# A change to a kernel

A Trainium2 kernel in raw Bass. Each change is traced through the code before it is run; then its result is given, and at the end why.

## The inputs

From the reference program:

~~~python
kernel_name = 'mk_dlrm_tower_d1_rec_r8_a581c6'
~~~

The reference program's inputs, by name, type and shape:

~~~text
r_dense_features: float32 [2048, 128]
ids: int32 [2048, 26]
tbl_0: float32 [1250, 128]
tbl_1: float32 [125000, 128]
tbl_2: float32 [12500, 128]
tbl_3: float32 [1250, 128]
tbl_4: float32 [1000, 128]
tbl_5: float32 [1250, 128]
tbl_6: float32 [1250, 128]
tbl_7: float32 [12500, 128]
tbl_8: float32 [1250, 128]
tbl_9: float32 [1000, 128]
tbl_10: float32 [1250, 128]
tbl_11: float32 [1000, 128]
tbl_12: float32 [1000, 128]
tbl_13: float32 [12500, 128]
tbl_14: float32 [1000, 128]
tbl_15: float32 [1250, 128]
tbl_16: float32 [1250, 128]
tbl_17: float32 [12500, 128]
tbl_18: float32 [12500, 128]
tbl_19: float32 [1250, 128]
tbl_20: float32 [1000, 128]
tbl_21: float32 [1000, 128]
tbl_22: float32 [1250, 128]
tbl_23: float32 [12500, 128]
tbl_24: float32 [12500, 128]
tbl_25: float32 [1000, 128]
W_top1: float32 [607, 512]
b_top1: float32 [512]
W_top2: float32 [512, 256]
b_top2: float32 [256]
W_top3: float32 [256, 1]
~~~

## The kernel

This version passes the check below. Lines that stand in the diff are not repeated here, as marked.

~~~python
from contextlib import ExitStack
import concourse.bass as bass
from concourse import mybir
BATCH, DIM = 2048, 128
ROWS = (1250, 125000, 12500, 1250, 1000, 1250, 1250, 12500, 1250, 1000, 1250, 1000, 1000, 12500, 1000, 1250,
        1250, 12500, 12500, 1250, 1000, 1000, 1250, 12500, 12500, 1000)
FIELDS = len(ROWS)
SHORT, LONG = 1000, 1250
LONGS = [f for f in range(FIELDS) if ROWS[f] == LONG][:2]
ONE_HOT = [f for f in range(FIELDS) if ROWS[f] == SHORT] + LONGS
GATHERED = [f for f in range(FIELDS) if f not in ONE_HOT]
PART_ROWS = 125
EVEN_ROWS = PART_ROWS // 16 * 16
VECTORS = FIELDS + 1
DENSE = VECTORS - 1
PAIRS = VECTORS * (VECTORS - 1) // 2
DELTAS = VECTORS // 2
TILE = 128
TILES = 2
CHUNK = TILES * TILE
CHUNKS = BATCH // CHUNK
# ... lines 22 to 40 stand in the diff
HOT_PAIRS = HOT // PAIR
PARTS = [ROWS[ONE_HOT[PAIR * j]] // PART_ROWS for j in range(HOT_PAIRS)]
FIRST_PART = [PAIR * sum(PARTS[:j]) for j in range(HOT_PAIRS + 1)]
FIRST_MASK = [sum(PARTS[:j]) for j in range(HOT_PAIRS + 1)]
MASKS = FIRST_MASK[-1]
MASK_RING = 6
ID_RING = 3
KINDS = [ROWS[SHORT_] // PART_ROWS for SHORT_ in (ONE_HOT[0], ONE_HOT[-1])]
HIDDEN1, HIDDEN2 = 512, 256
PAIR_TILES = 3
PAIR_ROWS = PAIRS // PAIR_TILES
KTILES = PAIR_TILES + 1
MTILES1, MTILES2 = HIDDEN1 // 128, HIDDEN2 // 128
WRAP = VECTORS + DELTAS - 1
SLOT = QUADS * CHUNK_GROUPS
SLOTS = VECTORS * WRAP + (VECTORS + 1) * (VECTORS - 1) + 1
FIRST_SLOT = VECTORS * (WRAP - DELTAS)
SCRATCH_DMAS = 2 * QUADS
def tile_batch(b):
    return range(b * BATCH_VECTORS, min((b + 1) * BATCH_VECTORS, TILE_ROWS))
def batch_of_row(g):
    return g // TILE_ROWS * TILE_BATCHES + g % TILE_ROWS // BATCH_VECTORS
def part_of(h, k):
    j, m = divmod(h, PAIR)
    return FIRST_PART[j] + m * PARTS[j] + k
def build(nc, dense, ids, ids_of_field, tables, w1, b1, w2, b2, w3, out):
    fp32, fp32r, int32 = mybir.dt.float32, mybir.dt.float32r, mybir.dt.int32
    ALU, ACT = mybir.AluOpType, mybir.ActivationFunctionType
    scratch = [nc.dram_tensor(f"scratch{n}", (SLOTS, QUADS, CHUNK_GROUPS), fp32, kind="Internal").ap()
               for n in range(2)]
    with ExitStack() as ctx:
        def sb(name, shape, dt=fp32):
            return ctx.enter_context(nc.sbuf_tensor(name, shape, dt))
        def ps(name, shape):
            return ctx.enter_context(nc.psum_tensor(name, shape, fp32))
        def sem(name):
            return ctx.enter_context(nc.semaphore(name))
        identity = sb("identity", [128, 128])
        row_of_int = sb("row_of_int", [128, len(KINDS)], int32)
        row_of = sb("row_of", [128, len(KINDS)])
        ids_sb = sb("ids_sb", [TILE, ALL_TILES, FIELDS], int32)
        hot_ids = sb("hot_ids", [128, ID_RING, PAIR * CHUNK], int32)
        masks = sb("masks", [PART_ROWS, MASK_RING, PAIR * CHUNK], fp32r)
        high = sb("high", [PART_ROWS, FIRST_PART[-1], DIM], fp32r)
        low = sb("low", [PART_ROWS, FIRST_PART[-1], DIM], fp32r)
        rows = sb("rows", [TILE, RING, DIM])
# ... lines 87 to 93 stand in the diff
        b1_sb = sb("b1_sb", [128, MTILES1])
        b2_sb = sb("b2_sb", [128, MTILES2])
        hidden1 = sb("hidden1", [128, MTILES1, CHUNK])
# ... lines 97 to 118 stand in the diff
        table_loaded = [sem(f"table_loaded{n}") for n in range(HOT)]
        weights_loaded = sem("weights_loaded")
# ... lines 121 to 127 stand in the diff
        mask_made = sem("mask_made")
# ... lines 129 to 134 stand in the diff
        step_kept = sem("step_kept")
        scratch_written = sem("scratch_written")
        pairs_loaded = sem("pairs_loaded")
        first_ready = sem("first_ready")
        first_kept = sem("first_kept")
        second_ready = sem("second_ready")
        second_kept = sem("second_kept")
        y_ready = sem("y_ready")
        y_kept = sem("y_kept")
        out_written = sem("out_written")
        WEIGHTS = 7
        CONSTANTS = 4
        def of_tile(t):
            return t % TILE_SLOTS * TILE
        def of_chunk(c, v, count):
            first, second = of_tile(TILES * c), of_tile(TILES * c + 1)
            whole = vectors[:, first:first + 1, v:v + 1]
            return bass.AP(whole.tensor, whole.offset,
                           [list(whole.ap[0]), [1, count], [(second - first) * VECTORS, TILES], [VECTORS, TILE]])
        block = ctx.enter_context(nc.Block())
        @block.sync
        def _(sp):
            def load_ids(n, tiles):
                sp.dma_start(ids_sb[:, tiles, :],
                             ids[tiles.start * TILE:tiles.stop * TILE, :].rearrange("(t p) f -> p t f", p=TILE))\
# ... lines 160 to 168 stand in the diff
                        .then_inc(table_loaded[h], 16)
            def load_hot_ids(c, j):
                n = c * HOT_PAIRS + j
                if c >= CHUNKS:
                    return
                if n >= ID_RING:
                    c_, j_ = divmod(n - ID_RING, HOT_PAIRS)
                    sp.wait_ge(mask_made, c_ * MASKS + FIRST_MASK[j_ + 1])
                sp.dma_start(hot_ids[:, n % ID_RING, :],
                             ids_of_field[c:c + 1, j * PAIR * CHUNK:(j + 1) * PAIR * CHUNK]
                             .broadcast_to([128, PAIR * CHUNK])).then_inc(hot_ids_loaded[n % ID_RING], 16)
            def load_dense(c):
# ... lines 181 to 197 stand in the diff
                    ):
                        height, width = rows_[1] - rows_[0], columns[1] - columns[0]
                        into = bass.AP(scratch[c % 2].tensor, slot * SLOT + q * CHUNK_GROUPS,
                                       [[(VECTORS + 1) * SLOT, height], [VECTORS * SLOT, width], [1, CHUNK_GROUPS]])
                        sp.dma_start(into, products[block_row + rows_[0]:block_row + rows_[1],
# ... lines 203 to 218 stand in the diff
            load_ids(0, slice(0, TILES))
            load_hot_ids(0, 0)
            load_table(0)
            load_table(1)
            load_ids(1, slice(TILES, ALL_TILES))
            load_hot_ids(0, 1)
            load_table(2)
            load_table(3)
            load_hot_ids(0, 2)
            load_table(4)
            load_table(5)
            load_dense(0)
            for h in range(6, HOT):
# ... lines 232 to 238 stand in the diff
                (w1_again, w1[PAIRS + DIM:PAIRS + 2 * DIM, :]),
                (w2_sb[:, :, :], w2.rearrange("(k p) n -> p k n", p=128)),
                (w3_sb[:, :], w3),
                (b1_sb[:, :], b1),
                (b2_sb[:, :], b2),
            ):
                sp.dma_start(into, source).then_inc(weights_loaded, 16)
            load_dense(1)
            load_hot_ids(1, 0)
            load_hot_ids(1, 1)
            load_hot_ids(1, 2)
            def chunk(i):
                write_products(i - 1)
                load_hot_ids(i, 3)
                load_hot_ids(i, 4)
                load_pairs(i - 1)
                load_hot_ids(i + 1, 0)
# ... lines 256 to 266 stand in the diff
        def _(pool):
            nc.gpsimd.memset(identity[:, :], 0.0).then_inc(constants_made, 1)
            for n, parts in enumerate(KINDS):
                nc.gpsimd.iota(row_of_int[:, n:n + 1], pattern=[[1, 1]], base=0, channel_multiplier=parts)\
                    .then_inc(constants_made, 1)
            pool.wait_ge(constants_made, CONSTANTS - 1)
            nc.gpsimd.affine_select(out=identity[:, :], in_=identity[:, :], compare_op=ALU.not_equal, fill=1.0,
                                    base=0, pattern=[[-1, 128]], channel_multiplier=1).then_inc(constants_made, 1)
            def gather(tile, b):
                last = tile * TILE_ROWS + tile_batch(b)[-1]
                if last >= RING:
                    pool.wait_ge(batch_ready, batch_of_row(last - RING) + 1)
                for v in tile_batch(b):
                    f = GATHERED[v]
                    pool.indirect_dma_start(
                        rows[:, (tile * TILE_ROWS + v) % RING, :], None, tables[f][:, :],
                        bass.IndirectOffsetOnAxis(ap=ids_sb[:, tile, f:f + 1], axis=0),
                    ).then_inc(rows_loaded[tile % TILES * TILE_BATCHES + b], 16)
            for tile in range(ALL_TILES):
                if tile == 0:
                    pool.wait_ge(ids_loaded[0], 16)
                if tile == TILES:
                    pool.wait_ge(ids_loaded[1], 16)
                for b in range(TILE_BATCHES):
                    gather(tile, b)
        @block.tensor
        def _(pe):
            def turn(t, b):
                if t >= ALL_TILES:
                    return
                n = t * TILE_BATCHES + b
                batch = tile_batch(b)
                pe.wait_ge(rows_loaded[t % TILES * TILE_BATCHES + b], (t // TILES + 1) * 16 * len(batch))
                if n >= 2:
                    pe.wait_ge(batch_kept, n - 1)
                for m, v in enumerate(batch):
                    last = nc.tensor.transpose(moved[:, n % 2, m * TILE:(m + 1) * TILE],
                                               rows[:, (t * TILE_ROWS + v) % RING, :], identity[:, :])
                last.then_inc(batch_ready, 1)
            def look_up(c, j):
                n = c * HOT_PAIRS + j
                if n >= 2:
                    pe.wait_ge(pair_kept, n - 1)
                if c == 0:
                    pe.wait_ge(low_made, PAIR * (j + 1))
                for k in range(PARTS[j]):
                    mask = c * MASKS + FIRST_MASK[j] + k
                    pe.wait_ge(mask_made, mask + 1)
                    for m in range(PAIR):
                        for part in (high, low):
                            last = nc.tensor.matmul(found[:, n % 2, m, :], part[:, part_of(j * PAIR + m, k), :],
                                                    masks[:, mask % MASK_RING, m * CHUNK:(m + 1) * CHUNK],
                                                    start=(part is high and m == 0 and k == 0),
                                                    stop=(part is low and m == PAIR - 1 and k == PARTS[j] - 1))
# ... lines 321 to 419 stand in the diff
                dve.wait_ge(high_made, h + 1)
# ... lines 421 to 433 stand in the diff
                    kind = KINDS.index(PARTS[j])
# ... lines 435 to 448 stand in the diff
                dve.wait_ge(dense_loaded[c % 2], 16 * (c // 2 + 1))
# ... lines 450 to 493 stand in the diff
                n = t * TILE_BATCHES + b
# ... lines 495 to 501 stand in the diff
                nc.scalar.activation(
                    vectors[:, at:at + TILE, batch[0]:batch[-1] + 1].rearrange("d s v -> d v s"),
                    moved[:, n % 2, 0:len(batch) * TILE].rearrange("d (v s) -> d v s", s=TILE), ACT.Copy)\
                    .then_inc(batch_kept, 1)
            def keep_step(c, s):
# ... lines 507 to 595 stand in the diff
        for b in range(a + 1, VECTORS):
            at[a, b] = DIM + len(at)
    reference = [f + 1 for f in GATHERED + ONE_HOT] + [0]
    order = []
    for delta in range(DELTAS, 0, -1):
        for i in range(VECTORS):
            a, b = reference[i], reference[(i + delta) % VECTORS]
            order.append(at[min(a, b), max(a, b)])
    return order + list(range(DIM)) + list(range(DIM + PAIRS, DIM + PAIRS + DIM))
def kernel(**inputs):
    import numpy as _np
    import concourse.bacc as _bacc
    from concourse import mybir as _mybir
    from concourse.bass_utils import run_bass_kernel_spmd as _run
    nc = _bacc.Bacc("TRN2", target_bir_lowering=False, num_devices=1)
    arrays = {}
    def declare(name, a):
        arrays[f"in_{name}_dram"] = _np.ascontiguousarray(a)
        return nc.dram_tensor(f"in_{name}_dram", a.shape, _mybir.dt.from_np(a.dtype), kind="ExternalInput").ap()
    def chunk_by_chunk(a):
        return a.reshape(CHUNKS, CHUNK, -1).transpose(0, 2, 1)
    dense = declare("dense", chunk_by_chunk(_np.asarray(inputs["r_dense_features"])).reshape(CHUNKS * DIM, CHUNK))
    ids = declare("ids", inputs["ids"])
    ids_of_field = declare("ids_of_field",
                           chunk_by_chunk(_np.asarray(inputs["ids"])[:, ONE_HOT]).reshape(CHUNKS, -1))
    tables = [declare(f"tbl_{f}", inputs[f"tbl_{f}"]) for f in range(FIELDS)]
    w1 = declare("w1", _np.asarray(inputs["W_top1"])[_w1_order()])
    def columns(name):
        return declare(name, _np.asarray(inputs[name]).reshape(-1, 128).T)
    rest = [columns("b_top1"), declare("W_top2", inputs["W_top2"]), columns("b_top2"), columns("W_top3")]
    out = nc.dram_tensor("out_0_dram", (BATCH, 1), _mybir.dt.float32, kind="ExternalOutput").ap()
    build(nc, dense, ids, ids_of_field, tables, w1, *rest, out)
    r = _run(nc, [arrays], core_ids=[0])
    return r.results[0]["out_0_dram"]
~~~

## The check

Each version is built for the chip and then run in the instruction-level simulator with its race detector on. The run must end, and the outputs must be finite and agree with the reference within bounds. A version can fail by a data race, a semaphore race, a deadlock, NaN or inf, wrong values, a read of memory that it has not written, or a refusal by the build. The simulator fills memory that was never written with NaN and refuses most reads of bytes that still belong to an earlier tile.

## Change 1, to the kernel above

~~~diff
--- before.py
+++ after.py
@@ -22,19 +22,17 @@
 ALL_TILES = CHUNKS * TILES
 BANK = 512
 QUADS = 4
-COUPLE = 2
-PRODUCT = COUPLE * VECTORS
-HALF_ARRAY = 64
-PRODUCT_ROWS = HALF_ARRAY + PRODUCT
+PRODUCT = QUADS * VECTORS
 CHUNK_GROUPS = CHUNK // QUADS
-STEP_GROUPS = 8
+STEP_GROUPS = BANK // PRODUCT
+STEP_BANKS = 3
 TILE_STEPS = TILE // QUADS // STEP_GROUPS
 CHUNK_STEPS = TILES * TILE_STEPS
 BATCH_VECTORS = BANK // TILE
 TILE_ROWS = len(GATHERED)
 TILE_BATCHES = -(-TILE_ROWS // BATCH_VECTORS)
 CHUNK_BATCHES = TILES * TILE_BATCHES
-RING = 28
+RING = 16
 TILE_SLOTS = 3
 PAIR = BANK // CHUNK
 HOT = len(ONE_HOT)
@@ -87,7 +85,7 @@
         vectors = sb("vectors", [DIM, TILE_SLOTS * TILE, VECTORS])
         products = sb("products", [128, PRODUCT, CHUNK_GROUPS])
         dense_sb = sb("dense_sb", [DIM, 2, CHUNK])
-        features = sb("features", [128, PAIR_TILES, CHUNK])
+        features = sb("features", [128, KTILES, CHUNK])
         w1_sb = sb("w1_sb", [128, KTILES, HIDDEN1])
         w2_sb = sb("w2_sb", [128, MTILES1, HIDDEN2])
         w3_sb = sb("w3_sb", [128, MTILES2])
@@ -97,22 +95,18 @@
         hidden2 = sb("hidden2", [128, MTILES2, CHUNK])
         y_sb = hidden2[0:1, 1, :]
         w1_again = hidden2[:, :, :].rearrange("p m n -> p (m n)")
-        spare = (vectors[:, 2 * TILE:3 * TILE, :].rearrange("p s v -> p (s v)"),
-                 products[:, :, :].rearrange("p x g -> p (x g)"),
-                 w1_sb[:, :, :].rearrange("p k n -> p (k n)"))
-        SPARE_TABLES = ((0, 1, 2), (3, 4, 5), (6, 7))
-        SPARE_AGAIN = ((8, 9),)
+        spare = ((vectors[:, 2 * TILE:3 * TILE, :].rearrange("p s v -> p (s v)"), (0, 1, 8)),
+                 (products[:, :, :].rearrange("p x g -> p (x g)"), (2, 3, 4, 5, 6, 7)),
+                 (w1_sb[:, :, :].rearrange("p k n -> p (k n)"), (9,)))
         def stage(h):
-            for waves in (SPARE_TABLES, SPARE_AGAIN):
-                for place, hs in zip(spare, waves):
-                    if h in hs:
-                        size = PARTS[h // PAIR] * DIM
-                        at = hs.index(h) * size
-                        return place[:, at:at + size].rearrange("p (k d) -> p k d", d=DIM)
+            for place, hs in spare:
+                if h in hs:
+                    at = sum(PARTS[before // PAIR] for before in hs[:hs.index(h)]) * DIM
+                    return place[:, at:at + PARTS[h // PAIR] * DIM].rearrange("p (k d) -> p k d", d=DIM)
         moved = ps("moved", [128, 2, BANK])
-        gram = ps("gram", [128, 2, BANK])
+        gram = ps("gram", [128, STEP_BANKS, BANK])
         found = ps("found", [128, 2, PAIR, CHUNK])
-        mlp = ps("mlp", [128, MTILES1, CHUNK])
+        mlp = ps("mlp", [128, 2, CHUNK])
         ids_loaded = [sem(f"ids_loaded{n}") for n in range(2)]
         hot_ids_loaded = [sem(f"hot_ids_loaded{n}") for n in range(ID_RING)]
         dense_loaded = [sem(f"dense_loaded{n}") for n in range(2)]
@@ -121,7 +115,6 @@
         constants_made = sem("constants_made")
         rows_loaded = [sem(f"rows_loaded{b}") for b in range(CHUNK_BATCHES)]
         rows_numbered = sem("rows_numbered")
-        gram_cleared = sem("gram_cleared")
         high_made = sem("high_made")
         low_made = sem("low_made")
         weights_summed = sem("weights_summed")
@@ -129,6 +122,7 @@
         mask_used = sem("mask_used")
         pair_kept = sem("pair_kept")
         dense_placed = sem("dense_placed")
+        dense_kept = sem("dense_kept")
         batch_ready = sem("batch_ready")
         batch_kept = sem("batch_kept")
         step_ready = sem("step_ready")
@@ -160,9 +154,6 @@
                     .then_inc(ids_loaded[n], 16)
             def load_table(h):
                 table, parts = tables[ONE_HOT[h]], PARTS[h // PAIR]
-                for hs, before in zip(SPARE_AGAIN, SPARE_TABLES):
-                    if h == hs[0]:
-                        sp.wait_ge(low_made, before[-1] + 1)
                 for p in (slice(0, EVEN_ROWS), slice(EVEN_ROWS, PART_ROWS)):
                     sp.dma_start(stage(h)[p, :, :],
                                  table[p.start * parts:p.stop * parts, :].rearrange("(p k) d -> p k d", k=parts))\
@@ -181,17 +172,14 @@
                 if c >= CHUNKS:
                     return
                 if c >= 2:
-                    sp.wait_ge(first_ready, 2 * (c - 1))
+                    sp.wait_ge(dense_kept, c - 1)
                 sp.dma_start(dense_sb[:, c % 2, :], dense[c * DIM:(c + 1) * DIM, :]).then_inc(dense_loaded[c % 2], 16)
             def write_products(c):
-                if not 0 <= c < CHUNKS:
-                    return
                 sp.wait_ge(step_kept, (c + 1) * CHUNK_STEPS)
                 if c >= 2:
                     sp.wait_ge(pairs_loaded, 16 * (c - 1))
                 for q in range(QUADS):
-                    couple, s = divmod(q, COUPLE)
-                    block_row, block_column = HALF_ARRAY * couple + VECTORS * s, VECTORS * (COUPLE - 1 - s)
+                    block_row, block_column = VECTORS * q, VECTORS * (QUADS - 1 - q)
                     for rows_, columns, slot in (
                         ((0, VECTORS - 1), (0, VECTORS - 1), VECTORS * (WRAP - VECTORS + 1)),
                         ((DELTAS + 1, VECTORS), (VECTORS - DELTAS, VECTORS), (VECTORS + 1) * (DELTAS + 1)),
@@ -203,16 +191,14 @@
                                                     block_column + columns[0]:block_column + columns[1], :])\
                             .then_inc(scratch_written, 16)
             def load_pairs(c):
-                if not 0 <= c < CHUNKS:
-                    return
                 sp.wait_ge(scratch_written, 16 * SCRATCH_DMAS * (c + 1))
                 if c:
-                    sp.wait_ge(first_ready, 2 * c)
-                sp.dma_start(features[0:PAIR_ROWS, :, :],
+                    sp.wait_ge(first_ready, MTILES1 * c)
+                sp.dma_start(features[0:PAIR_ROWS, 0:PAIR_TILES, :],
                              scratch[c % 2][FIRST_SLOT:FIRST_SLOT + PAIRS, :, :]
                              .rearrange("(k p) q g -> p k (q g)", p=PAIR_ROWS)).then_inc(pairs_loaded, 16)
             def store_y(c):
-                if not 0 <= c < CHUNKS:
+                if c < 0:
                     return
                 sp.wait_ge(y_kept, c + 1)
                 sp.dma_start(out[c * CHUNK:(c + 1) * CHUNK, :].rearrange("b o -> o b"), y_sb).then_inc(out_written, 16)
@@ -232,7 +218,7 @@
                 load_table(h)
             load_hot_ids(0, 3)
             load_hot_ids(0, 4)
-            sp.wait_ge(low_made, SPARE_TABLES[-1][-1] + 1)
+            sp.wait_ge(low_made, HOT)
             for into, source in (
                 (w1_sb[0:PAIR_ROWS, 0:PAIR_TILES, :], w1[0:PAIRS, :].rearrange("(k p) n -> p k n", p=PAIR_ROWS)),
                 (w1_sb[:, PAIR_TILES, :], w1[PAIRS:PAIRS + DIM, :]),
@@ -256,11 +242,12 @@
                 load_hot_ids(i + 1, 1)
                 load_dense(i + 1)
                 load_hot_ids(i + 1, 2)
-                store_y(i - 1)
+                store_y(i - 2)
             for i in range(1, CHUNKS):
                 chunk(i)
             write_products(CHUNKS - 1)
             load_pairs(CHUNKS - 1)
+            store_y(CHUNKS - 2)
             store_y(CHUNKS - 1)
             sp.wait_ge(out_written, 16 * CHUNKS)
         @block.gpsimd
@@ -321,99 +308,139 @@
                     last.then_inc(mask_used, 1)
             def multiply(c, s):
                 n = c * CHUNK_STEPS + s
-                if n == 0:
-                    pe.wait_ge(gram_cleared, 1)
                 if s == 0:
                     pe.wait_ge(batch_kept, c * CHUNK_BATCHES + TILE_BATCHES)
                     pe.wait_ge(pair_kept, (c + 1) * HOT_PAIRS)
                     pe.wait_ge(dense_placed, c + 1)
                 if s == TILE_STEPS:
                     pe.wait_ge(batch_kept, (c + 1) * CHUNK_BATCHES)
-                if n >= 2:
-                    pe.wait_ge(step_kept, n - 1)
+                if n >= STEP_BANKS:
+                    pe.wait_ge(step_kept, n + 1 - STEP_BANKS)
                 t, of_step = divmod(s, TILE_STEPS)
                 for g in range(STEP_GROUPS):
                     at = of_tile(c * TILES + t) + (of_step * STEP_GROUPS + g) * QUADS
-                    for couple in range(QUADS // COUPLE):
-                        two = vectors[:, at + couple * COUPLE:at + (couple + 1) * COUPLE, :]\
-                            .rearrange("d s v -> d (s v)")
-                        to = couple * HALF_ARRAY
-                        last = nc.tensor.matmul(gram[to:to + PRODUCT, n % 2, g * PRODUCT:(g + 1) * PRODUCT],
-                                                two, two, start=True, stop=True, tile_position=(0, to))
+                    four = vectors[:, at:at + QUADS, :].rearrange("d s v -> d (s v)")
+                    last = nc.tensor.matmul(gram[0:PRODUCT, n % STEP_BANKS, g * PRODUCT:(g + 1) * PRODUCT],
+                                            four, four, start=True, stop=True)
                 last.then_inc(step_ready, 1)
-            def first_layer(c, half):
+            def first_layer(c, m):
                 if c < 0:
                     return
-                if half == 0:
+                if m == 0:
                     pe.wait_ge(pairs_loaded, 16 * (c + 1))
-                    pe.wait_ge(dense_loaded[c % 2], 16 * (c // 2 + 1))
+                    pe.wait_ge(dense_kept, c + 1)
                     if c == 0:
                         pe.wait_ge(weights_summed, 1)
                     else:
-                        pe.wait_ge(second_kept, c)
+                        pe.wait_ge(second_kept, MTILES2 * c)
                         pe.wait_ge(y_kept, c)
-                for m in range(2 * half, 2 * half + 2):
-                    for k in range(KTILES):
-                        if k < PAIR_TILES:
-                            height, by = PAIR_ROWS, features[0:PAIR_ROWS, k, :]
-                        else:
-                            height, by = DIM, dense_sb[:, c % 2, :].rearrange("d (g q) -> d q g", q=QUADS)
-                        last = nc.tensor.matmul(mlp[:, m, :], w1_sb[0:height, k, m * 128:(m + 1) * 128], by,
-                                                start=(k == 0), stop=(k == KTILES - 1))
+                if m >= 2:
+                    pe.wait_ge(first_kept, MTILES1 * c + m - 1)
+                for k in range(KTILES):
+                    height = PAIR_ROWS if k < PAIR_TILES else DIM
+                    last = nc.tensor.matmul(mlp[:, m % 2, :], w1_sb[0:height, k, m * 128:(m + 1) * 128],
+                                            features[0:height, k, :], start=(k == 0), stop=(k == KTILES - 1))
                 last.then_inc(first_ready, 1)
-            def second_layer(c):
+            def second_layer(c, m):
                 if c < 0:
                     return
-                pe.wait_ge(first_kept, 2 * c + 2)
-                for m in range(MTILES2):
-                    for k in range(MTILES1):
-                        last = nc.tensor.matmul(mlp[:, m, :], w2_sb[:, k, m * 128:(m + 1) * 128], hidden1[:, k, :],
-                                                start=(k == 0), stop=(k == MTILES1 - 1))
+                if m == 0:
+                    pe.wait_ge(first_kept, MTILES1 * (c + 1))
+                for k in range(MTILES1):
+                    last = nc.tensor.matmul(mlp[:, m, :], w2_sb[:, k, m * 128:(m + 1) * 128], hidden1[:, k, :],
+                                            start=(k == 0), stop=(k == MTILES1 - 1))
                 last.then_inc(second_ready, 1)
             def last_layer(c):
                 if c < 0:
                     return
-                pe.wait_ge(second_kept, c + 1)
+                pe.wait_ge(second_kept, MTILES2 * (c + 1))
                 for m in range(MTILES2):
-                    last = nc.tensor.matmul(mlp[0:1, 2, :], w3_sb[:, m:m + 1], hidden2[:, m, :],
+                    last = nc.tensor.matmul(mlp[0:1, 0, :], w3_sb[:, m:m + 1], hidden2[:, m, :],
                                             start=(m == 0), stop=(m == MTILES2 - 1))
                 last.then_inc(y_ready, 1)
+            def first_chunk():
+                turn(0, 0)
+                look_up(0, 0)
+                turn(0, 1)
+                look_up(0, 1)
+                turn(0, 2)
+                look_up(0, 2)
+                turn(0, 3)
+                look_up(0, 3)
+                turn(1, 0)
+                look_up(0, 4)
+                turn(1, 1)
+                multiply(0, 0)
+                multiply(0, 1)
+                multiply(0, 2)
+                turn(1, 2)
+                multiply(0, 3)
+                multiply(0, 4)
+                multiply(0, 5)
+                turn(1, 3)
+                multiply(0, 6)
+                multiply(0, 7)
+                multiply(0, 8)
+                turn(2, 0)
+                multiply(0, 9)
+                multiply(0, 10)
+                turn(2, 1)
+                multiply(0, 11)
+                multiply(0, 12)
+                turn(2, 2)
+                multiply(0, 13)
+                multiply(0, 14)
+                turn(2, 3)
+                multiply(0, 15)
             def chunk(i):
                 a_next, b_now = TILES * (i + 1), TILES * i + 1
+                c = i - 1 if i < CHUNKS - 1 else -1
                 look_up(i, 0)
                 turn(b_now, 0)
+                last_layer(i - 2)
                 look_up(i, 1)
                 turn(b_now, 1)
                 look_up(i, 2)
                 turn(b_now, 2)
                 look_up(i, 3)
                 turn(b_now, 3)
-                first_layer(i - 1, 0)
                 look_up(i, 4)
-                turn(a_next, 0)
-                first_layer(i - 1, 1)
-                turn(a_next, 1)
-                second_layer(i - 1)
-                turn(a_next, 2)
+                first_layer(c, 0)
                 multiply(i, 0)
                 multiply(i, 1)
-                last_layer(i - 1)
+                turn(a_next, 0)
+                first_layer(c, 1)
                 multiply(i, 2)
                 multiply(i, 3)
-                turn(a_next, 3)
+                first_layer(c, 2)
                 multiply(i, 4)
                 multiply(i, 5)
+                turn(a_next, 1)
+                first_layer(c, 3)
                 multiply(i, 6)
                 multiply(i, 7)
+                multiply(i, 8)
+                second_layer(c, 0)
+                multiply(i, 9)
+                multiply(i, 10)
+                turn(a_next, 2)
+                second_layer(c, 1)
+                multiply(i, 11)
+                multiply(i, 12)
+                turn(a_next, 3)
+                multiply(i, 13)
+                multiply(i, 14)
+                multiply(i, 15)
             pe.wait_ge(constants_made, CONSTANTS)
-            for b in range(TILE_BATCHES):
-                turn(0, b)
-            for i in range(CHUNKS):
+            first_chunk()
+            for i in range(1, CHUNKS):
                 chunk(i)
-            first_layer(CHUNKS - 1, 0)
-            first_layer(CHUNKS - 1, 1)
-            second_layer(CHUNKS - 1)
-            last_layer(CHUNKS - 1)
+            for c in (CHUNKS - 2, CHUNKS - 1):
+                for m in range(MTILES1):
+                    first_layer(c, m)
+                for m in range(MTILES2):
+                    second_layer(c, m)
+                last_layer(c)
         @block.vector
         def _(dve):
             def split(h):
@@ -421,13 +448,10 @@
                 p = slice(part_of(h, 0), part_of(h, PARTS[h // PAIR]))
                 nc.vector.tensor_tensor(low[:, p, :], stage(h)[0:PART_ROWS, :, :], high[:, p, :].bitcast(fp32),
                                         ALU.subtract).then_inc(low_made, 1)
-            def make_masks(c, j, ks):
-                if c >= CHUNKS:
-                    return
+            def make_masks(c, j):
                 n = c * HOT_PAIRS + j
-                if ks.start == 0:
-                    dve.wait_ge(hot_ids_loaded[n % ID_RING], 16 * (n // ID_RING + 1))
-                for k in ks:
+                dve.wait_ge(hot_ids_loaded[n % ID_RING], 16 * (n // ID_RING + 1))
+                for k in range(PARTS[j]):
                     mask = c * MASKS + FIRST_MASK[j] + k
                     if mask >= MASK_RING:
                         dve.wait_ge(mask_used, mask + 1 - MASK_RING)
@@ -435,14 +459,6 @@
                     nc.vector.tensor_scalar(masks[:, mask % MASK_RING, :], hot_ids[0:PART_ROWS, n % ID_RING, :],
                                             row_of[0:PART_ROWS, kind:kind + 1], float(k),
                                             ALU.subtract, ALU.is_equal).then_inc(mask_made, 1)
-            def keep_pair(c, j):
-                n = c * HOT_PAIRS + j
-                if j == 0 and c >= 1:
-                    dve.wait_ge(step_ready, c * CHUNK_STEPS)
-                dve.wait_ge(mask_used, c * MASKS + FIRST_MASK[j + 1])
-                nc.vector.tensor_copy(of_chunk(c, TILE_ROWS + j * PAIR, PAIR),
-                                      found[:, n % 2, :, :].rearrange("d v (t s) -> d v t s", t=TILES))\
-                    .then_inc(pair_kept, 1)
             def place_dense(c):
                 if c >= 1:
                     dve.wait_ge(step_ready, c * CHUNK_STEPS)
@@ -450,44 +466,46 @@
                 nc.vector.tensor_copy(of_chunk(c, DENSE, 1),
                                       dense_sb[:, c % 2, :].rearrange("d (v t s) -> d v t s", v=1, t=TILES))\
                     .then_inc(dense_placed, 1)
-            def chunk(i):
-                for j in range(HOT_PAIRS):
-                    ahead = 2 if i or j else 0
-                    if i == 0:
-                        split(PAIR * j)
-                        split(PAIR * j + 1)
-                        if j:
-                            make_masks(i, j, range(0, 2))
-                            keep_pair(i, j - 1)
-                            make_masks(i, j, range(2, PARTS[j]))
-                        else:
-                            make_masks(i, j, range(0, PARTS[j]))
-                    else:
-                        make_masks(i, j, range(0, 2))
-                        if j:
-                            keep_pair(i, j - 1)
-                        else:
-                            keep_pair(i - 1, HOT_PAIRS - 1)
-                        make_masks(i, j, range(2, PARTS[j]))
-                    if j == 1:
-                        place_dense(i)
+            def keep_dense(c):
+                if c:
+                    dve.wait_ge(first_ready, MTILES1 * c)
+                dve.wait_ge(dense_loaded[c % 2], 16 * (c // 2 + 1))
+                nc.vector.tensor_copy(features[:, PAIR_TILES, :].rearrange("d (q g) -> d q g", q=QUADS),
+                                      dense_sb[:, c % 2, :].rearrange("d (g q) -> d q g", q=QUADS))\
+                    .then_inc(dense_kept, 1)
             dve.wait_ge(constants_made, CONSTANTS)
             nc.vector.tensor_copy(row_of[:, :], row_of_int[:, :]).then_inc(rows_numbered, 1)
-            nc.vector.memset(gram[0:HALF_ARRAY, :, :], 0.0).then_inc(gram_cleared, 1)
             dve.wait_ge(rows_numbered, 1)
-            for i in range(CHUNKS):
-                chunk(i)
-                if i == 0:
-                    dve.wait_ge(weights_loaded, 16 * WEIGHTS)
-                    nc.vector.tensor_tensor(w1_sb[:, PAIR_TILES, :], w1_sb[:, PAIR_TILES, :], w1_again[:, :],
-                                            ALU.add).then_inc(weights_summed, 1)
-            keep_pair(CHUNKS - 1, HOT_PAIRS - 1)
+            for j in range(HOT_PAIRS):
+                split(PAIR * j)
+                split(PAIR * j + 1)
+                make_masks(0, j)
+            place_dense(0)
+            dve.wait_ge(weights_loaded, 16 * WEIGHTS)
+            nc.vector.tensor_tensor(w1_sb[:, PAIR_TILES, :], w1_sb[:, PAIR_TILES, :], w1_again[:, :],
+                                    ALU.add).then_inc(weights_summed, 1)
+            for i in range(1, CHUNKS):
+                make_masks(i, 0)
+                place_dense(i)
+                make_masks(i, 1)
+                keep_dense(i - 1)
+                for j in range(2, HOT_PAIRS):
+                    make_masks(i, j)
+            keep_dense(CHUNKS - 1)
         @block.scalar
         def _(act):
             def round_table(h):
                 act.wait_ge(table_loaded[h], 32)
                 p = slice(part_of(h, 0), part_of(h, PARTS[h // PAIR]))
                 nc.scalar.activation(high[:, p, :], stage(h)[0:PART_ROWS, :, :], ACT.Copy).then_inc(high_made, 1)
+            def keep_pair(c, j):
+                n = c * HOT_PAIRS + j
+                if j == 0 and c >= 1:
+                    act.wait_ge(step_ready, c * CHUNK_STEPS)
+                act.wait_ge(mask_used, c * MASKS + FIRST_MASK[j + 1])
+                nc.scalar.activation(of_chunk(c, TILE_ROWS + j * PAIR, PAIR),
+                                     found[:, n % 2, :, :].rearrange("d v (t s) -> d v t s", t=TILES), ACT.Copy)\
+                    .then_inc(pair_kept, 1)
             def keep_batch(t, b):
                 if t >= ALL_TILES:
                     return
@@ -495,7 +513,7 @@
                 batch = tile_batch(b)
                 at = of_tile(t)
                 if b == 0 and t == TILE_SLOTS - 1:
-                    act.wait_ge(low_made, SPARE_AGAIN[0][-1] + 1)
+                    act.wait_ge(low_made, HOT)
                 if b == 0 and t >= TILE_SLOTS:
                     act.wait_ge(step_ready, (t - TILE_SLOTS + 1) * TILE_STEPS)
                 act.wait_ge(batch_ready, n + 1)
@@ -507,89 +525,134 @@
                 n = c * CHUNK_STEPS + s
                 first = s * STEP_GROUPS
                 if n == 0:
-                    act.wait_ge(low_made, SPARE_TABLES[1][-1] + 1)
+                    act.wait_ge(low_made, HOT)
                 if s == 0 and c:
                     act.wait_ge(scratch_written, 16 * SCRATCH_DMAS * c)
                 act.wait_ge(step_ready, n + 1)
                 nc.scalar.activation(
-                    products[0:PRODUCT_ROWS, ::-1, first:first + STEP_GROUPS].rearrange("p x g -> p g x"),
-                    gram[0:PRODUCT_ROWS, n % 2, 0:STEP_GROUPS * PRODUCT].rearrange("p (g x) -> p g x", g=STEP_GROUPS),
+                    products[0:PRODUCT, ::-1, first:first + STEP_GROUPS].rearrange("p x g -> p g x"),
+                    gram[0:PRODUCT, n % STEP_BANKS, 0:STEP_GROUPS * PRODUCT]
+                    .rearrange("p (g x) -> p g x", g=STEP_GROUPS),
                     ACT.Copy).then_inc(step_kept, 1)
-            def keep_first(c, half):
+            def keep_first(c, m):
                 if c < 0:
                     return
-                if half == 0 and c:
-                    act.wait_ge(second_ready, c)
-                act.wait_ge(first_ready, 2 * c + half + 1)
-                for m in range(2 * half, 2 * half + 2):
-                    last = nc.scalar.activation(hidden1[:, m, :], mlp[:, m, :], ACT.Relu, bias=b1_sb[:, m:m + 1])
-                last.then_inc(first_kept, 1)
-            def keep_second(c):
+                if m == 0 and c:
+                    act.wait_ge(second_ready, MTILES2 * c)
+                act.wait_ge(first_ready, MTILES1 * c + m + 1)
+                nc.scalar.activation(hidden1[:, m, :], mlp[:, m % 2, :], ACT.Relu, bias=b1_sb[:, m:m + 1])\
+                    .then_inc(first_kept, 1)
+            def keep_second(c, m):
                 if c < 0:
                     return
-                if c == 0:
-                    act.wait_ge(weights_summed, 1)
-                else:
-                    act.wait_ge(out_written, 16 * c)
-                act.wait_ge(second_ready, c + 1)
-                for m in range(MTILES2):
-                    last = nc.scalar.activation(hidden2[:, m, :], mlp[:, m, :], ACT.Relu, bias=b2_sb[:, m:m + 1])
-                last.then_inc(second_kept, 1)
+                if m == 0:
+                    if c == 0:
+                        act.wait_ge(weights_summed, 1)
+                    else:
+                        act.wait_ge(out_written, 16 * c)
+                act.wait_ge(second_ready, MTILES2 * c + m + 1)
+                nc.scalar.activation(hidden2[:, m, :], mlp[:, m, :], ACT.Relu, bias=b2_sb[:, m:m + 1])\
+                    .then_inc(second_kept, 1)
             def keep_y(c):
                 if c < 0:
                     return
                 act.wait_ge(y_ready, c + 1)
                 nc.scalar.activation(
                     y_sb.rearrange("o (g q) -> o q g", q=QUADS),
-                    mlp[0:1, 2, :].rearrange("o (q g) -> o q g", q=QUADS), ACT.Copy).then_inc(y_kept, 1)
+                    mlp[0:1, 0, :].rearrange("o (q g) -> o q g", q=QUADS), ACT.Copy).then_inc(y_kept, 1)
+            def first_chunk():
+                round_table(0)
+                keep_batch(0, 0)
+                round_table(1)
+                round_table(2)
+                keep_batch(0, 1)
+                round_table(3)
+                keep_pair(0, 0)
+                round_table(4)
+                keep_batch(0, 2)
+                round_table(5)
+                keep_pair(0, 1)
+                round_table(6)
+                keep_batch(0, 3)
+                round_table(7)
+                keep_pair(0, 2)
+                round_table(8)
+                keep_batch(1, 0)
+                round_table(9)
+                keep_pair(0, 3)
+                keep_batch(1, 1)
+                keep_pair(0, 4)
+                keep_step(0, 0)
+                keep_step(0, 1)
+                keep_step(0, 2)
+                keep_batch(1, 2)
+                keep_step(0, 3)
+                keep_step(0, 4)
+                keep_step(0, 5)
+                keep_batch(1, 3)
+                keep_step(0, 6)
+                keep_step(0, 7)
+                keep_step(0, 8)
+                keep_batch(2, 0)
+                keep_step(0, 9)
+                keep_step(0, 10)
+                keep_batch(2, 1)
+                keep_step(0, 11)
+                keep_step(0, 12)
+                keep_batch(2, 2)
+                keep_step(0, 13)
+                keep_step(0, 14)
+                keep_batch(2, 3)
+                keep_step(0, 15)
             def chunk(i):
                 a_next, b_now = TILES * (i + 1), TILES * i + 1
-                if i:
-                    keep_batch(b_now, 0)
-                    keep_batch(b_now, 1)
-                    keep_batch(b_now, 2)
-                    keep_batch(b_now, 3)
-                keep_first(i - 1, 0)
-                keep_batch(a_next, 0)
-                keep_first(i - 1, 1)
-                keep_batch(a_next, 1)
-                keep_second(i - 1)
-                keep_batch(a_next, 2)
+                c = i - 1 if i < CHUNKS - 1 else -1
+                keep_pair(i, 0)
+                keep_batch(b_now, 0)
+                keep_y(i - 2)
+                keep_pair(i, 1)
+                keep_batch(b_now, 1)
+                keep_pair(i, 2)
+                keep_batch(b_now, 2)
+                keep_pair(i, 3)
+                keep_batch(b_now, 3)
+                keep_pair(i, 4)
+                keep_first(c, 0)
                 keep_step(i, 0)
                 keep_step(i, 1)
-                keep_y(i - 1)
+                keep_batch(a_next, 0)
+                keep_first(c, 1)
                 keep_step(i, 2)
                 keep_step(i, 3)
-                keep_batch(a_next, 3)
+                keep_first(c, 2)
                 keep_step(i, 4)
                 keep_step(i, 5)
+                keep_batch(a_next, 1)
+                keep_first(c, 3)
                 keep_step(i, 6)
                 keep_step(i, 7)
-            round_table(0)
-            round_table(1)
-            keep_batch(0, 0)
-            round_table(2)
-            keep_batch(0, 1)
-            round_table(3)
-            keep_batch(0, 2)
-            round_table(4)
-            keep_batch(0, 3)
-            round_table(5)
-            keep_batch(1, 0)
-            round_table(6)
-            round_table(7)
-            keep_batch(1, 1)
-            round_table(8)
-            round_table(9)
-            keep_batch(1, 2)
-            keep_batch(1, 3)
+                keep_step(i, 8)
+                keep_second(c, 0)
+                keep_step(i, 9)
+                keep_step(i, 10)
+                keep_batch(a_next, 2)
+                keep_second(c, 1)
+                keep_step(i, 11)
+                keep_step(i, 12)
+                keep_batch(a_next, 3)
+                keep_step(i, 13)
+                keep_step(i, 14)
+                keep_step(i, 15)
+            first_chunk()
             act.wait_ge(weights_loaded, 16 * WEIGHTS)
-            for i in range(CHUNKS):
+            for i in range(1, CHUNKS):
                 chunk(i)
-            keep_first(CHUNKS - 1, 0)
-            keep_first(CHUNKS - 1, 1)
-            keep_second(CHUNKS - 1)
-            keep_y(CHUNKS - 1)
+            for c in (CHUNKS - 2, CHUNKS - 1):
+                for m in range(MTILES1):
+                    keep_first(c, m)
+                for m in range(MTILES2):
+                    keep_second(c, m)
+                keep_y(c)
 def _w1_order():
     at = {}
     for a in range(VECTORS):
~~~

### Trace

1. Hunks in order.
 - Constants: `PRODUCT` 54→108, `STEP_GROUPS` 8→4, `STEP_BANKS = 3`, `RING` 28→16, so `TILE_STEPS` is 8 and `CHUNK_STEPS` is 16.
 - Buffers: `features` gains a fourth slice; `spare`/`stage` are relaid without reuse.
 - PSUM: `gram` goes to 3 banks and `mlp` to `[128, 2, CHUNK]`.
 - Semaphores: `gram_cleared` goes and `dense_kept` arrives.
 - SP: waits of `load_table`, `load_dense`, `load_pairs` and weights change; `write_products` uses four blocks; `store_y` lags two chunks.
 - PE: one matmul per group; `first_layer` and `second_layer` work per m; new orders in `first_chunk`, `chunk` and the tail.
 - DVE: `keep_pair` leaves, `keep_dense` arrives, the gram memset goes.
 - ACT: `keep_pair` arrives; `keep_first`/`keep_second` work per m; new order.

2. Space. There are 8 fields of 1000 rows, so HOT=10, GATHERED=16, HOT_PAIRS=5, PARTS=(8,8,8,8,10), MASKS=42, 84 parts. SBUF bytes per partition: identity 512, small tiles about 48, ids_sb 1664, hot_ids 6144, masks 12288, high and low 86016, rows 8192, vectors 41472, products 108·64·4=27648, dense_sb 2048, features 4096, w1 8192, w2 4096, hidden1 4096, hidden2 2048. The sum is about 208560. The usable space is about 208 KiB, leaving about 4 KB. PSUM: moved 2, gram 3, found 2, and mlp 2·256·4=2048 bytes, one bank: eight in all. Both fit.

3. Staging. The vectors place has 128·27=3456 elements; tables 0, 1, 8 need 1024+1024+1280=3328. Products has 6912 and tables 2 to 7 need 6144. The w1 place has 2048 and table 9 needs 1280. No two tables share bytes, so the removed `low_made` wait in `load_table` is not missed. Later overwrites are held by `act.wait_ge(low_made, HOT)` for tile 2 and step 0, and by `sp.wait_ge(low_made, HOT)` for weights.

4. Gather ring of 16. Tile 1 batch 0 ends at row 19 and waits for `batch_ready` 1, the transposes of rows 0 to 3. Could `rows_loaded` be met by the wrong tile? Tile t+2 reaches it only after tile t+1's same batch was transposed, which PE does after consuming tile t's count. Ordered.

5. Gram. `four` is 108 columns, so output is 108 partitions by 108 columns and four groups use 432 of 512 words. Every element in `gram[0:PRODUCT, ..., 0:432]` is written, so the removed memset leaves nothing unread-before-write. Step n waits `step_kept, n + 1 - STEP_BANKS`: step 3 waits for 1, freeing bank 0. The reversed x places block q at column 27·(3−q), matching `block_column`.

6. First chunk, deadlock question. PE `look_up(0,2)` needs pair_kept 1; ACT does `keep_pair(0,0)` after `round_table(3)`. `look_up(0,3)` needs low_made 8; ACT reaches `round_table(7)` after `keep_batch(0,3)`, whose transpose PE issues earlier. `look_up(0,4)` needs table 9, behind `keep_batch(1,0)`, and `turn(1,0)` precedes it. `multiply(0,6)` is followed by 7 and 8; step 8 needs batch_kept 8, and `turn(1,3)` precedes. No cycle.

7. Middle chunk i=3, c=2. `first_layer(2,0)` waits pairs_loaded 48, dense_kept 3, second_kept 4, y_kept 2. `last_layer(1)` is earlier in the same chunk and `keep_dense(2)` waits first_ready 8 from chunk 2. `keep_second(2,0)` waits out_written 32; SP's `store_y(1)` in chunk 3 follows `load_hot_ids(4,2)`, which needs masks of (3,4), consumed by `look_up(3,4)` before that. It progresses. In the tail, `store_y(6)` follows `load_pairs(7)`, which needs first_ready 28 from `first_layer(6,3)`, and `keep_second(6,0)` needs only out_written 96 from `store_y(5)`. No cycle.

8. Vectors and dense. `keep_pair(c,0)` and `place_dense(c)` wait step_ready 16c, so the slots are free. `load_dense(c)` waits `dense_kept, c - 1`; `place_dense(c-2)` precedes that `keep_dense` on DVE's FIFO. `keep_dense(c)` waits `first_ready, MTILES1 * c`, so the old slice 3 has been read.

9. The mlp bank. Previously m=0,1 lay in one bank and m=2,3 in another: a half was read while PE wrote the other bank. Now m%2 selects halves of a single 2 KiB bank. `first_layer(c, 1)` has no wait of its own, because `if m >= 2` begins at m=2. Does something before it order `keep_first(c,0)`'s read of `mlp[:, 0, :]`?

10. Chunk 3, c=2: after `first_layer(2,0)` PE runs `multiply(3,0)` and `multiply(3,1)`. The latter, n=49, waits step_kept 47, met by chunk 2's steps. `turn(8,0)`, n=32, waits batch_kept 31, met by `keep_batch(7,2)`, which ACT runs before `keep_first(2,0)`. None waits on anything after `keep_first(2,0)`. Thus the matmul into `mlp[:, 1, :]` and the ACT read of `mlp[:, 0, :]`, same bank and same quadrants, are unordered.

11. In the tail it is plainer: `first_layer(6,0)` and `first_layer(6,1)` are adjacent on PE, while ACT starts its read on first_ready 25, just as PE writes m=1. At m=2 PE waits first_kept for m=0 only; ACT may then read m=1 beside its write. `second_layer(c,1)` likewise has no wait against `keep_second(c,0)`. The bytes are disjoint, and each finished group's values survive the next `start`, which clears bits, not data. The Trainium skill's PSUM page says, however, that disjoint columns of one bank and quadrant still collide, and asks for guarding by bank rather than address.

12. Weighing: staging, ring, gram, dense copies and semaphore orders close. What remains is the PE write against the ACT read in mlp's only bank, first at chunk 1 between `first_layer(0,1)` and `keep_first(0,0)`, and near certain in the tail. Values would be right if only bytes were compared; with bank conflicts counted, the forecast is a data race.

Verdict before the run: it fails with a data race (chance of passing: 33 in 100).

### Result

The version failed with a data race.

~~~text
PsumBankConflict: PSUM bank conflict (core 0): PE WRITE(mlp) and the earlier Activation READ(mlp) both use PSUM bank 7, partitions 0-31, and nothing orders them: the earlier instruction is Activation instruction #53 and engine PE is only synchronized with Activation instructions through #52.
Prior Instruction I-5069 : ACT Activation wait:S[first_ready]>=1 out=[dt.float32@hidden1_set:[[1024, 128], [1, 256]]] in=[dt.float32@mlp_set:[[512, 128], [1, 256]], dt.float32@b1_sb_set:[[4, 128], [1, 1]], 1, 0] func=ActivationFunctionType.Relu  update:S[first_kept]++1
Current Instruction I-1767 :  PE Matmult out=[dt.float32@mlp_set+256:[[512, 128], [1, 256]]] in=[dt.float32@features_set:[[1024, 117], [1, 256]], dt.float32@w1_sb_set+128:[[2048, 117], [1, 128]]] start_tensor_calc=True stop_tensor_calc=False tile_size=(128, 128) tile_position=(0, 0) 
~~~

## Trying a fix

Steps 9 to 12 found this. Activation #53 is `keep_first(0, 0)`, waiting on `first_ready` 1; the PE write at `mlp_set+256` is `first_layer(0, 1)`. PE knows Activation only through #52, `keep_pair(1, 4)`. Step 11's `second_layer(c, 1)` needs the same cure.

~~~diff
--- before.py
+++ after.py
@@ -335,6 +335,6 @@
                         pe.wait_ge(second_kept, MTILES2 * c)
                         pe.wait_ge(y_kept, c)
-                if m >= 2:
-                    pe.wait_ge(first_kept, MTILES1 * c + m - 1)
+                if m:
+                    pe.wait_ge(first_kept, MTILES1 * c + m)
                 for k in range(KTILES):
                     height = PAIR_ROWS if k < PAIR_TILES else DIM
@@ -347,4 +347,6 @@
                 if m == 0:
                     pe.wait_ge(first_kept, MTILES1 * (c + 1))
+                else:
+                    pe.wait_ge(second_kept, MTILES2 * c + m)
                 for k in range(MTILES1):
                     last = nc.tensor.matmul(mlp[:, m, :], w2_sb[:, k, m * 128:(m + 1) * 128], hidden1[:, k, :],
~~~

Each later write into the one `mlp` bank now follows the read of the previous half; `first_layer(c, 0)`, `second_layer(c, 0)` and `last_layer` already wait for all earlier reads. The new risk is deadlock, but Activation reaches each awaited copy after work that PE issued earlier, and `keep_second(c, 0)` needs only `store_y(c - 1)`, whose masks and `keep_y` come before. All eight banks stay in use. A fault hidden later in the run remains possible but unlikely. Chance of passing: 91 in 100.

The patched version passed the check.

The run reported neither race and no deadlock; the patched version was not run on a chip. The patch cures the fault: each write into `mlp` follows the read that could meet it in the bank. It gives up overlapping one half's write with the other half's read, which a single bank cannot allow. The `second_layer` hunk was not tested alone. The change otherwise stays, and the printed lines show no other place to mend.

## Why change 1 failed

The rule, from the message and the Trainium skill's PSUM page: accesses of two engines to one bank × quadrant need an order, even at disjoint columns. Before the change m=0,1 and m=2,3 lay in separate banks, written and read by halves, and `second_layer` signalled only after both its outputs. On a chip, wherever the write and the read overlap in time, the result is `PSUM_COLLISION`, with colliding reads mostly wrong (not run here).

The trace in hindsight. The forecast was right. Steps 9 and 10 decided it, and step 12 names the reported pair. The recount agrees: 208560 bytes, eight banks, step_kept 47 for n=49, batch_kept 31 for n=32. Step 11's second place, `second_layer(c, 1)` against `keep_second(c, 0)`, was also unordered by the code, though the failing run stopped before it; the patched version gives it a wait of its own. The passing run found no fault in the staging, ring, gram and dense changes of steps 3 to 8. Nothing rested on left-out lines.

To carry over. When a change shrinks a PSUM tile or alternates between its parts, compute each part's bank in bytes: halves of one 2 KiB bank on the same partition quadrants are no double buffer between TensorE writes and another engine's reads, and the next write must be ordered after the previous read.
